# A change to a kernel

A Trainium2 kernel in Tile for eight cores. Each change is traced through the code before it is run; then its result is given, and at the end why.

## The inputs

From the reference program:

~~~python
kernel_name = 'mk_flamingo_gated_d1_seqx_r8_21f7b5'
~~~

The reference program's inputs, by name, type and shape, before any split over the cores:

~~~text
x: bfloat16 [64, 64, 256]
ctx_2048: bfloat16 [64, 64, 256]
g_xattn: bfloat16 [1]
g_ffn: bfloat16 [1]
L0_xattn_Wq: bfloat16 [256, 256]
L0_xattn_Wk: bfloat16 [256, 256]
L0_xattn_Wv: bfloat16 [256, 256]
L0_ffn_w_gate: bfloat16 [1024, 256]
L0_ffn_w_up: bfloat16 [1024, 256]
L0_ffn_w_down: bfloat16 [256, 1024]
~~~

## The kernel

This version passes the check below.

~~~python
import math
import ml_dtypes
import numpy as np
from concourse import bass_isa, mybir
from concourse.kernels.custom_comms.operand import get_peer_info
from concourse.libnrt import ArmIdentity
BF = mybir.dt.bfloat16
F32 = mybir.dt.float32
ALU = mybir.AluOpType
ACT = mybir.ActivationFunctionType
CORES = ("core_a", "core_b", "hbm")
N_ARMS = 128
def input_shard_spec():
    return {
        "x": (CORES, None, None),
        "ctx_2048": (CORES, None, None),
        "L0_ffn_w_gate": (CORES, None),
        "L0_ffn_w_up": (CORES, None),
        "L0_ffn_w_down": (None, CORES),
    }
def _constants():
    p = np.arange(128)
    ones8 = ((p[:, None] // 8) == (np.arange(32)[None, :] % 16)) * 0.125
    back = [(np.arange(128)[:, None] == 32 * r + (p[None, :] // 8)) for r in range(4)]
    masks = ((p[:, None] // 8) % 4) == np.arange(4)[None, :]
    return np.concatenate([ones8, masks, *back], axis=1).astype(ml_dtypes.bfloat16)
def kernel(tc, ins, outs):
    nc = tc.nc
    x_in, c_in, out = ins["x"], ins["ctx_2048"], outs[0]
    groups = [list(range(8))]
    pa_of = {ArmIdentity(k, n=N_ARMS).logical: ArmIdentity(k, n=N_ARMS).pa for k in range(N_ARMS)}
    with (
        tc.sbuf_pool(name="const", bufs=1) as cp,
        tc.sbuf_pool(name="work", bufs=1) as wp,
        tc.psum_pool(name="psB", bufs=7) as psB,
        tc.psum_pool(name="psW", bufs=1) as psW,
    ):
        def ps(shape, dt, name):
            return psB.tile(shape, dt, tag="B", name=name)
        wall = wp.tile([128, 8, 768], BF, name="wall")
        recv = wp.tile([128, 8, 4, 256], BF, name="recv")
        with tc.collective(replica_groups=groups, shared_outs=[wall[:], recv[:]], sems=4) as cc:
            x = wp.tile([128, 4, 256], BF, name="x")
            ctx = wp.tile([128, 4, 256], BF, name="ctx")
            wq = wp.tile([128, 2, 256], BF, name="wq")
            wkv = wp.tile([128, 2, 2, 256], BF, name="wkv")
            wgu = wp.tile([128, 2, 256], BF, name="wgu")
            wd = wp.tile([128, 2, 128], BF, name="wd")
            cons = cp.tile([128, 36 + 512], BF, name="cons")
            gg = cp.tile([128, 2], BF, name="gg")
            table = nc.inline_tensor(_constants(), name="own_consts")
            xr = x_in[:, :, :].rearrange("(t b) n d -> (b n) t d", b=2)
            cr = c_in[:, :, :].rearrange("(t b) n d -> (b n) t d", b=2)
            nc.scalar.preload_act_table_set("natural_log_exp_and_others")
            nc.sync.dma_start(x[:, 0:2, :], xr[:, 0:2, :])
            nc.scalar.dma_start(wkv[:, 0], ins["L0_xattn_Wk"][:, :].rearrange("(p two) i -> p two i", two=2))
            nc.sync.dma_start(wkv[:, 1], ins["L0_xattn_Wv"][:, :].rearrange("(p two) i -> p two i", two=2))
            nc.scalar.dma_start(ctx[:, 0:2, :], cr[:, 0:2, :])
            nc.sync.dma_start(wq[:], ins["L0_xattn_Wq"][:, :].rearrange("(o p) i -> p o i", p=128))
            nc.sync.dma_start(ctx[:, 2:4, :], cr[:, 2:4, :])
            nc.sync.dma_start(x[:, 2:4, :], xr[:, 2:4, :])
            nc.sync.dma_start(cons[:, 0:548], table[:, 0:548])
            nc.sync.dma_start(gg[:, 1:2], ins["g_ffn"][None, :].to_broadcast([128, 1]))
            nc.sync.dma_start(wgu[:, 0, :], ins["L0_ffn_w_gate"][:, :])
            nc.sync.dma_start(wgu[:, 1, :], ins["L0_ffn_w_up"][:, :])
            nc.sync.dma_start(wd[:], ins["L0_ffn_w_down"][:, :].rearrange("(o p) i -> p o i", p=128))
            nc.sync.dma_start(gg[:, 0:1], ins["g_xattn"][None, :].to_broadcast([128, 1]))
            zeros = cp.tile([128, 512], BF, name="zeros")
            nc.vector.memset(zeros[:], 0.0)
            ident = cp.tile([128, 128], BF, name="ident")
            nc.gpsimd.memset(ident[:], 1.0)
            nc.gpsimd.affine_select(out=ident[:], in_=ident[:], pattern=[[-1, 128]], compare_op=ALU.is_equal,
                                    fill=0.0, base=0, channel_multiplier=1)
            ident = ident[:]
            ones8 = cons[:, 0:32]
            ones_col = cp.tile([128, 1], BF, name="ones_col")
            nc.gpsimd.memset(ones_col[:], 1.0)
            ones_col = ones_col[:]
            euler = cp.tile([128, 1], F32, name="euler")
            negone = cp.tile([128, 1], F32, name="negone")
            back = [cons[:, 36 + r * 128 : 164 + r * 128] for r in range(4)]
            masks = cp.tile([128, 4], F32, name="masks")
            tg = cp.tile([128, 2], F32, name="tg")
            eps = cp.tile([128, 1], F32, name="eps")
            neghalf = cp.tile([128, 1], F32, name="neghalf")
            nc.gpsimd.memset(neghalf[:], -0.5)
            nc.gpsimd.memset(eps[0:64, :], 1e-6)
            nc.gpsimd.memset(eps[64:128, :], 1e-11)
            epsvar = cp.tile([128, 64], BF, name="epsvar")
            nc.gpsimd.memset(epsvar[:], 1e-6 / 256)
            epsvar = epsvar[:]
            vbt = wp.tile([128, 4, 32, 9], BF, name="vb")
            nc.gpsimd.memset(vbt[:], 1.0)
            nc.gpsimd.tensor_copy(masks[:], cons[:, 32:36])
            nc.gpsimd.memset(euler[:], math.e)
            nc.gpsimd.memset(negone[:], -1.0)
            steps = {}
            def step(f):
                steps[f.__name__.rstrip("_")] = f
                return f
            def move(eng, dst, src):
                (eng.copy if eng is nc.scalar else eng.tensor_copy)(dst, src)
            def scaled(eng, dst, src, col):
                if eng is nc.scalar:
                    eng.activation(dst, src, ACT.Copy, scale=col)
                else:
                    eng.tensor_scalar(dst, src, col, None, ALU.mult)
            def rsqrt(dst, src, e, tmp):
                nc.scalar.activation(tmp, src, ACT.Ln, bias=e)
                nc.scalar.activation(dst, tmp, ACT.Exp, scale=-0.5)
            def halves(h):
                return slice(h * 256, (h + 1) * 256)
            P = {}
            warm = psW.tile([128, 512], F32, name="warm")
            @step
            def fill(n):
                for c0 in range(0, n, 512):
                    c = min(512, n - c0)
                    nc.tensor.matmul(warm[:, 0:c], zeros[:, 0:128], zeros[:, 0:c], start=True, stop=True)
            st = wp.tile([128, 4, 6], F32, name="st")
            mv = wp.tile([128, 4, 2], F32, name="mv")
            xc_t = wp.tile([128, 4, 256], BF, name="xc")
            @step
            def bn(h):
                for t in (h * 2, h * 2 + 1):
                    nc.vector.bn_stats(st[:, t, :], x[:, t, :])
                for t in (h * 2, h * 2 + 1):
                    nc.vector.bn_aggr(mv[:, t, :], st[:, t, :])
            @step
            def xn(h):
                for t in (h * 2, h * 2 + 1):
                    nc.vector.tensor_scalar(xc_t[:, t, :], x[:, t, :], mv[:, t, 0:1], None, ALU.subtract)
            cTt = wp.tile([128, 2, 512], BF, name="cT")
            xTt = wp.tile([128, 2, 512], BF, name="xT")
            wT = {w: wp.tile([128, 2, 256], BF, name=w + "T") for w in ("wq", "wk", "wv")}
            def transposed(key, blocks):
                P[key] = pt = ps([128, 1024], BF, key)
                for i, b in enumerate(blocks):
                    nc.tensor.transpose(pt[:, i * 128 : (i + 1) * 128], b, ident)
            def token_blocks(src, h):
                return [src[:, t, ib * 128 : (ib + 1) * 128] for ib in range(2) for t in (h * 2, h * 2 + 1)]
            def weight_blocks(src):
                return [src(ob)[:, ib * 128 : (ib + 1) * 128] for ib in range(2) for ob in range(2)]
            def untile(key, dst, eng):
                move(eng, dst, P[key][:, 0:512].rearrange("p (a b) -> p a b", a=2))
            @step
            def tc_(h):
                transposed("tc%d" % h, token_blocks(ctx, h))
            @step
            def tx(h):
                transposed("tx%d" % h, token_blocks(xc_t, h))
            @step
            def cT(h, eng):
                untile("tc%d" % h, cTt[:, :, halves(h)], eng)
            @step
            def xT(h, eng):
                untile("tx%d" % h, xTt[:, :, halves(h)], eng)
            xsq = wp.tile([128, 2, 512], BF, name="xsq")
            @step
            def xq(h, eng):
                if eng is nc.scalar:
                    eng.activation(xsq[:, :, halves(h)], xTt[:, :, halves(h)], ACT.Square)
                else:
                    eng.tensor_tensor(xsq[:, :, halves(h)], xTt[:, :, halves(h)], xTt[:, :, halves(h)], ALU.mult)
            steps["twk"] = lambda: transposed("twk", weight_blocks(lambda ob: wkv[:, ob, 0, :]))
            steps["twv"] = lambda: transposed("twv", weight_blocks(lambda ob: wkv[:, ob, 1, :]))
            steps["twq"] = lambda: transposed("twq", weight_blocks(lambda ob: wq[:, ob, :]))
            steps["wkT"] = lambda eng: untile("twk", wT["wk"][:], eng)
            steps["wvT"] = lambda eng: untile("twv", wT["wv"][:], eng)
            steps["wqT"] = lambda eng: untile("twq", wT["wq"][:], eng)
            steps["tge"] = lambda: nc.scalar.activation(tg[:], gg[:], ACT.Exp, scale=2.0)
            def gate():
                nc.vector.tensor_scalar(tg[:], tg[:], 1.0, None, ALU.add)
                nc.vector.reciprocal(tg[:], tg[:])
                nc.vector.tensor_scalar(tg[:], tg[:], -2.0, 1.0, ALU.mult, ALU.add)
            steps["tg"] = gate
            mine = wp.tile([128, 768], BF, name="mine")
            @step
            def tf():
                P["tf"] = pt = ps([128, 1024], BF, "tffn")
                for wi in range(2):
                    for ib in range(2):
                        nc.tensor.transpose(pt[:, (wi * 2 + ib) * 128 : (wi * 2 + ib + 1) * 128],
                                            wgu[:, wi, ib * 128 : (ib + 1) * 128], ident)
                for o in range(2):
                    nc.tensor.transpose(pt[:, (4 + o) * 128 : (5 + o) * 128], wd[:, o, :], ident)
            @step
            def mi(eng):
                move(eng, mine[:, 0:512], P["tf"][:, 0:512])
                scaled(eng, mine[:, 512:768], P["tf"][:, 512:768], tg[:, 1:2])
            def share_weights():
                cc.remote_dma_broadcast_einops(wall[:], mine[:], remote_sem=cc.sems[0], repeat="R p f -> S p R f")
                cc.wait_inc(cc.sems[0], 16, acquire=[wall[:]])
            steps["wall"] = share_weights
            knt = wp.tile([128, 2, 512], BF, name="kn")
            qnt = wp.tile([128, 2, 512], BF, name="qn")
            qm = wp.tile([128, 2, 4, 512], BF, name="qm")
            raw = wp.tile([128, 2, 2, 512], BF, name="raw")
            sq = wp.tile([128, 2, 2, 512], BF, name="sq")
            lnq = wp.tile([128, 2, 256], F32, name="lnq")
            rstd_t = wp.tile([128, 2, 256], BF, name="rstd")
            for c, name in enumerate("kq"):
                def proj(h, c=c):
                    P[c, h] = p = ps([128, 512], F32, "kq")
                    w, rhs = ((wT["wk"], cTt), (wT["wq"], xTt))[c]
                    for ft in range(2):
                        for ib in range(2):
                            nc.tensor.matmul(p[:, ft * 256 : (ft + 1) * 256], w[:, ib, ft * 128 : (ft + 1) * 128],
                                             rhs[:, ib, halves(h)], start=ib == 0, stop=ib == 1)
                def square(h, c=c):
                    nc.scalar.activation(sq[:, h, c, :], P[c, h][:], ACT.Square)
                def keep(h, eng, c=c):
                    move(eng, raw[:, h, c, :], P[c, h][:])
                def headsums(h, c=c):
                    if ("ss", h) not in P:
                        P["ss", h] = ps([128, 256], F32, "ss")
                    ss = P["ss", h]
                    if c == 1:
                        for ib in range(2):
                            nc.tensor.matmul(ss[64:128, :], epsvar, xsq[:, ib, halves(h)], start=ib == 0, stop=False,
                                             skip_group_check=True)
                    for ft in range(2):
                        r0 = c * 64 + ft * 32
                        nc.tensor.matmul(ss[r0 : r0 + 32, :], ones8, sq[:, h, c, ft * 256 : (ft + 1) * 256],
                                         start=c == 0, stop=True, skip_group_check=True)
                def spread(h, c=c):
                    P["rb", c, h] = rb = ps([128, 512], F32, "rb")
                    for ft in range(2):
                        nc.tensor.matmul(rb[:, ft * 256 : (ft + 1) * 256], back[c * 2 + ft], rstd_t[:, h, :],
                                         start=True, stop=True)
                def normed(h, c=c):
                    nc.vector.tensor_tensor(
                        (knt, qnt)[c][:, :, halves(h)], raw[:, h, c, :].rearrange("p (f n) -> p f n", f=2),
                        P["rb", c, h][:].rearrange("p (f n) -> p f n", f=2), ALU.mult)
                for suffix, f in zip("psrhbn", (proj, square, keep, headsums, spread, normed)):
                    steps[name + suffix] = f
            @step
            def rstd(h):
                rsqrt(rstd_t[:, h, :], P["ss", h][:], eps[:], lnq[:, h, :])
            @step
            def m(h, j, eng):
                scaled(eng, qm[:, :, j, halves(h)], qnt[:, :, halves(h)], masks[:, j : j + 1])
            @step
            def pv(h):
                P["pv", h] = p = ps([128, 2, 256], F32, "pv")
                wv = wT["wv"]
                for t in range(2):
                    c0 = h * 256 + t * 128
                    for ib in range(2):
                        nc.tensor.matmul(p[:, t, 0:128], cTt[:, ib, c0 : c0 + 128], wv[:, ib, 0:128],
                                         start=ib == 0, stop=ib == 1)
                    for b in range(2):
                        for ib in range(2):
                            nc.tensor.matmul(p[(1 - b) * 64 : (2 - b) * 64, t, 128:256],
                                             cTt[:, ib, c0 + b * 64 : c0 + b * 64 + 64], wv[:, ib, 128:256],
                                             start=ib == 0, stop=ib == 1)
            @step
            def vb(t, eng):
                scaled(eng, vbt[:, t, :, 0:8], P["pv", t // 2][:, t % 2, :].rearrange("p (h d) -> p h d", d=8), tg[:, 0:1])
            ex = wp.tile([128, 4, 4, 4, 2, 64], BF, name="ex")
            on = wp.tile([128, 4, 256], BF, name="on")
            x2 = wp.tile([128, 4, 256], BF, name="x2")
            rec = wp.tile([128, 4, 32], F32, name="rec")
            @step
            def S(t, g):
                P["s", t, g] = ps([128, 512], F32, "s")
                scores_into(P["s", t, g], t, g)
            def scores_into(sp, t, g):
                for ft in range(2):
                    for b in range(2):
                        tok = slice(t * 128 + b * 64, t * 128 + b * 64 + 64)
                        r = (b + ft) % 2
                        nc.tensor.matmul(
                            sp[r * 64 : (r + 1) * 64, :].rearrange("p (j f n) -> p j f n", j=4, f=2)[:, :, ft, :],
                            knt[g * 32 : (g + 1) * 32, ft, tok], qm[g * 32 : (g + 1) * 32, ft, :, tok],
                            start=True, stop=True, skip_group_check=True)
            @step
            def E(t, g):
                nc.scalar.activation(ex[:, t, g].rearrange("p j f n -> p (j f n)"), P["s", t, g][:], ACT.Exp, scale=8.0**-0.5)
            @step
            def M(t, g):
                if g == 0:
                    P["po", t] = [ps([128, 16, 9], F32, "po") for _ in range(2)]
                attend(t, g)
            def attend(t, g):
                for j in range(4):
                    for ft in range(2):
                        i = g * 4 + j
                        for b in range(2):
                            r = (b + ft) % 2
                            rows = slice(r * 64, (r + 1) * 64)
                            nc.tensor.matmul(P["po", t][ft][b * 64 : (b + 1) * 64, i, :], ex[rows, t, g, j, ft, :],
                                             vbt[rows, t, ft * 16 + i, :], start=True, stop=True)
            @step
            def pr(t):
                for ft in range(2):
                    nc.vector.reciprocal(rec[:, t, ft * 16 : (ft + 1) * 16], P["po", t][ft][:, :, 8])
            @step
            def pn(t):
                for ft in range(2):
                    nc.vector.tensor_tensor(
                        on[:, t, ft * 128 : (ft + 1) * 128].rearrange("p (h d) -> p h d", d=8), P["po", t][ft][:, :, 0:8],
                        rec[:, t, ft * 16 : (ft + 1) * 16].unsqueeze(2).to_broadcast([128, 16, 8]), ALU.mult)
            steps["px"] = lambda t: nc.vector.tensor_tensor(x2[:, t, :], on[:, t, :], x[:, t, :], ALU.add)
            xmt = wp.tile([128, 4, 256], BF, name="xm")
            xn2 = wp.tile([128, 2, 512], BF, name="xn2")
            hid = wp.tile([128, 8, 512], BF, name="hid")
            res = wp.tile([128, 4, 256], BF, name="res")
            st2 = wp.tile([128, 4, 6], F32, name="st2")
            mv2 = wp.tile([128, 4, 2], F32, name="mv2")
            rs2 = wp.tile([128, 4], F32, name="rs2")
            act = wp.tile([128, 4, 2, 512], BF, name="act")
            steps["pb"] = lambda t: nc.vector.bn_stats(st2[:, t, :], x2[:, t, :])
            steps["pa"] = lambda t: nc.vector.bn_aggr(mv2[:, t, :], st2[:, t, :])
            steps["pe"] = lambda t: nc.vector.tensor_scalar(rs2[:, t : t + 1], mv2[:, t, 1:2], 1e-5, None, ALU.add)
            steps["pw"] = lambda t: nc.gpsimd.tensor_tensor(rs2[:, t : t + 1], rs2[:, t : t + 1], neghalf[:], ALU.pow)
            steps["xm"] = lambda t: nc.vector.tensor_scalar(
                xmt[:, t, :], x2[:, t, :], mv2[:, t, 0:1], rs2[:, t : t + 1], ALU.subtract, ALU.mult)
            @step
            def tm(t):
                P["tm", t] = ps([128, 2, 128], BF, "tm")
                flip(t)
            def flip(t):
                for ib in range(2):
                    nc.tensor.transpose(P["tm", t][:, ib, :], xmt[:, t, ib * 128 : (ib + 1) * 128], ident)
            steps["xt"] = lambda t: nc.vector.tensor_copy(xn2[:, :, t * 128 : (t + 1) * 128], P["tm", t][:])
            steps["tab"] = lambda: nc.scalar.preload_act_table_set("silu_and_others")
            def hidden(t, r, c):
                for k in range(4):
                    for ib in range(2):
                        c0 = c * 256 + ib * 128
                        nc.tensor.matmul(P["gu", c, t, r][:, k * 128 : (k + 1) * 128], wall[:, r * 4 + k, c0 : c0 + 128],
                                         xn2[:, ib, t * 128 : (t + 1) * 128], start=ib == 0, stop=ib == 1)
            for c, name in enumerate("GU"):
                def new_hidden(t, r, c=c):
                    P["gu", c, t, r] = ps([128, 512], F32, "gu")
                    hidden(t, r, c)
                steps[name] = new_hidden
            steps["L"] = lambda t, r: nc.scalar.activation(act[:, t, r, :], P["gu", 0, t, r][:], ACT.Silu)
            steps["H"] = lambda t, r: nc.vector.tensor_tensor(
                hid[:, r * 4 : r * 4 + 4, t * 128 : (t + 1) * 128], P["gu", 1, t, r][:].rearrange("p (k n) -> p k n", k=4),
                act[:, t, r, :].rearrange("p (k n) -> p k n", k=4), ALU.mult)
            @step
            def O(t):
                P["o", t] = p = ps([128, 256], F32, "pd")
                for o in range(8):
                    nc.tensor.matmul(p[:], hid[:, o, t * 128 : (t + 1) * 128], wall[:, o, 512:768], start=o == 0, stop=o == 7)
            steps["R"] = lambda t: nc.vector.tensor_tensor(res[:, t, :], P["o", t][:], x2[:, t, :], ALU.add)
            steps["send"] = lambda *tiles: send(1 + max(0, tiles[-1] - 1), list(tiles))
            squares, over = act[:, 0:2], act[:, 2, 0, :]
            count = wp.tile([128, 1], BF, name="count")
            flag = wp.tile([1, 1], mybir.dt.int32, name="flag")
            @step
            def fa(h, c):
                v = (knt, qnt)[c][:, :, halves(h)]
                nc.gpsimd.tensor_tensor(squares[:, h, c, :].rearrange("p (f n) -> p f n", f=2), v, v, ALU.mult)
            @step
            def fb():
                P["ms"] = p = ps([128, 512], F32, "ms")
                for h in range(2):
                    for c in range(2):
                        for ft in range(2):
                            r0 = c * 64 + ft * 32
                            nc.tensor.matmul(p[r0 : r0 + 32, halves(h)], ones8, squares[:, h, c, ft * 256 : (ft + 1) * 256],
                                             start=True, stop=True, skip_group_check=True)
            @step
            def fc():
                with nc.allow_low_precision("only whether the count is zero matters"):
                    nc.vector.tensor_scalar(over, P["ms"][:], 2.0, 0.0, ALU.is_gt, ALU.add, accum_out=count[:])
            @step
            def fp():
                P["count"] = p = ps([128, 8], F32, "count")
                nc.tensor.matmul(p[0:1, 0:1], count[:], ones_col, start=True, stop=True)
            @step
            def fd():
                nc.vector.tensor_copy(flag[:], P["count"][0:1, 0:1])
            @step
            def fl():
                P["bad"] = nc.values_load(
                    flag[0:1, 0:1], skip_runtime_bounds_check_because="it is only compared with 0",
                    engines=(mybir.EngineType.Pool,))
            g1 = wp.tile([128, 8192], F32, name="g1")
            g2 = wp.tile([128, 9216], F32, name="g2")
            g3 = wp.tile([128, 72, 2, 64], BF, name="g3")
            gk = wp.tile([128, 128], F32, name="gk")
            gv = wp.tile([128, 16, 9], F32, name="gv")
            gr = wp.tile([128, 8], F32, name="gr")
            gs = g1[:, 0:1024].rearrange("p (h n) -> p h n", n=64)
            gm = g2[:, 0:2048].rearrange("p (b h n) -> p b h n", b=2, n=64)
            gx = g2[:, 2048:4096].rearrange("p (b h n) -> p b h n", b=2, n=64)
            g1h = g1[:].bitcast(BF).rearrange("p (f n) -> p f n", n=128)
            g2h = g2[:].bitcast(BF)[:, 0:16384].rearrange("p (f n) -> p f n", n=128)
            bands = [slice(0, 64), slice(64, 128)]
            def fold(ap, w):
                while w > 1:
                    w //= 2
                    nc.gpsimd.tensor_tensor(ap[:, :, 0:w], ap[:, :, 0:w], ap[:, :, w : 2 * w], ALU.add)
            def on_every_partition(src):
                nc.gpsimd.tensor_tensor(g1h, ident.unsqueeze(2).to_broadcast([128, 128, 128]),
                                        src.unsqueeze(1).to_broadcast([128, 128, 128]), ALU.mult)
                nc.gpsimd.partition_all_reduce(g2h, g1h, 128, bass_isa.ReduceOp.add)
            def diagonal(ap, n):
                nc.gpsimd.tensor_tensor(ap, ap, ident.unsqueeze(1).to_broadcast([128, n, 128]), ALU.mult)
                fold(ap, 128)
            def attend_again(t, ft):
                tok = slice(t * 128, t * 128 + 128)
                on_every_partition(knt[:, ft, tok])
                diagonal(g2h, 128)
                nc.gpsimd.tensor_copy(gk[:], g2h[:, :, 0])
                on_every_partition(qnt[:, ft, tok])
                for b, rows in enumerate(bands):
                    nc.gpsimd.tensor_tensor(
                        g1[rows, 0:8192].rearrange("p (f n) -> p f n", n=64), g2h[rows, :, b * 64 : b * 64 + 64],
                        gk[rows, :].unsqueeze(2).to_broadcast([64, 128, 64]), ALU.mult)
                g4 = g1[:, 0:8192].rearrange("p (h d n) -> p h d n", d=8, n=64)
                fold(g4, 8)
                nc.gpsimd.memset(gx, -3e38)
                for b, rows in enumerate(bands):
                    nc.gpsimd.tensor_copy(gx[rows, b], g4[rows, :, 0, :])
                nc.gpsimd.partition_all_reduce(gm, gx, 128, bass_isa.ReduceOp.max)
                for b, rows in enumerate(bands):
                    nc.gpsimd.tensor_tensor(gs[rows], gx[rows, b], gm[rows, b], ALU.subtract)
                flat = g1[:, 0:1024]
                nc.gpsimd.tensor_scalar(flat, flat, 8.0**-0.5, None, ALU.mult)
                nc.gpsimd.tensor_tensor(flat, euler[:].to_broadcast([128, 1024]), flat, ALU.pow)
                v = vbt[:, t, 0:16, :]
                if ft == 1:
                    for rows, other in zip(bands, bands[::-1]):
                        nc.gpsimd.tensor_copy(gv[rows], vbt[other, t, 16:32, :])
                    v = gv[:]
                for hh in range(2):
                    h8 = slice(hh * 8, hh * 8 + 8)
                    for b, rows in enumerate(bands):
                        nc.gpsimd.tensor_tensor(
                            g3[rows, :, b, :].rearrange("p (h d) n -> p h d n", d=9),
                            gs[rows, h8, :].unsqueeze(2).to_broadcast([64, 8, 9, 64]),
                            v[rows, h8, :].unsqueeze(3).to_broadcast([64, 8, 9, 64]), ALU.mult)
                    nc.gpsimd.partition_all_reduce(g2[:], g3[:].rearrange("p f b n -> p (f b n)"), 128, bass_isa.ReduceOp.add)
                    o3 = g2[:].rearrange("p (f n) -> p f n", n=128)
                    diagonal(o3, 72)
                    o4 = o3[:, :, 0].rearrange("p (h d) -> p h d", d=9)
                    nc.gpsimd.tensor_tensor(gr[:], o4[:, :, 8], negone[:].to_broadcast([128, 8]), ALU.pow)
                    nc.gpsimd.tensor_tensor(
                        on[:, t, ft * 128 + hh * 64 : ft * 128 + hh * 64 + 64].rearrange("p (h d) -> p h d", d=8),
                        o4[:, :, 0:8], gr[:].unsqueeze(2).to_broadcast([128, 8, 8]), ALU.mult)
            @step
            def guard(h):
                with tc.If(P["bad"] > 0):
                    nc.gpsimd.memset(g3[:], 0.0)
                    for t in range(2 * h, 2 * h + 2):
                        for ft in range(2):
                            attend_again(t, ft)
                    pair = slice(2 * h, 2 * h + 2)
                    w = g1[:, 0:512].rearrange("p (t i) -> p t i", t=2)
                    nc.gpsimd.tensor_tensor(x2[:, pair, :], on[:, pair, :], x[:, pair, :], ALU.add)
                    nc.gpsimd.tensor_copy(w, x2[:, pair, :])
                    fold(w, 256)
                    nc.gpsimd.tensor_scalar(mv2[:, pair, 0], w[:, :, 0], 1.0 / 256, None, ALU.mult)
                    nc.gpsimd.tensor_tensor(w, x2[:, pair, :], mv2[:, pair, 0:1].to_broadcast([128, 2, 256]), ALU.subtract)
                    nc.gpsimd.tensor_tensor(w, w, w, ALU.mult)
                    fold(w, 256)
                    nc.gpsimd.tensor_scalar(rs2[:, pair], w[:, :, 0], 1.0 / 256, 1e-5, ALU.mult, ALU.add)
            orr = out[:, :, :].rearrange("(r t b) n d -> (b n) r t d", r=8, b=2)
            first = [True]
            def send(sem, tiles):
                hs = slice(tiles[0], tiles[-1] + 1)
                for arm in tc.SwitchCoreId([mybir.EngineType.Pool, mybir.EngineType.SP], n=N_ARMS):
                    rank = arm.logical % 8
                    if rank != 0:
                        peer = get_peer_info(arm.pa, pa_of[arm.logical - rank])
                        cc.remote_dma(
                            recv[:, rank, hs, :], res[:, hs, :], remote_sem=cc.sems[sem],
                            pid=peer.peer_pid, routing_id=peer.peer_routing_id, dma_engine_mask=peer.peer_dma_mask)
                    else:
                        total = sum(
                            bin(get_peer_info(pa_of[arm.logical + r], arm.pa).peer_dma_mask).count("1") for r in range(1, 8))
                        cc.wait_inc(cc.sems[sem], total, acquire=[recv[:, :, hs, :]])
                        nc.sync.dma_start(orr[:, 0, hs, :], res[:, hs, :])
                        for t in tiles:
                            nc.sync.dma_start(orr[:, 1:8, t, :], recv[:, 1:8, t, :])
            V, A = nc.vector, nc.scalar
            E = mybir.EngineType
            order = """
                fill:3072 bn0 xn0 twk tc0 twq cT0.V tx0 wkT.A wqT.A bn1 tc1 kp0 cT1.V twv xT0.A qp0 xn1 xq0.V kp1 ks0
                wvT.V qs0 tx1 xT1.V kh0 tge qh0 ks1 rstd0 pv0 qp1 tg xq1.V kr0.V vb1.V vb0.V qb0 kh1 qr0.A kb0 qn0 qs1
                kr1.A qr1.A kn0 m03.V tf m02.V qh1 m01.V pv1 m00.V rstd1 qb1 S00 mi.V S01 kb1 fa01 E00 qn1 kn1 fill:512
                S11 S02 m12.V S03 fa00 m13.V fa11 E01 S10 m11.V M00 E02 M01 fill:128 M02 S12 E03 E10 wall E11 M03 m10.V
                vb2.V fa10 S30 E12 pr0 S13 pn0 fb M10 E13 E30 M11 fc px0 M12 M13 fp S32 S20 S31 vb3.V pb0 fd fl pr1 E32
                fill:512 pn1 E31 S33 M30 S21 pa0 px1 E33 S23 S22 M31 pe0 pb1 pa1 M32 pe1 guard0 pw0 pw1 E20 M33 xm0 tm0
                pr3 xt0 xm1 E21 pn3 px3 M20 E22 M21 M22 G01 E23 M23 G00 tm1 pr2 pb3 pn2 tab pa3 px2 L01 xt1 U01 G10 pb2
                U00 pe3 L00 G11 pa2 U10 pe2 guard1 H01 pw3 H00 xm3 L10 L11 pw2 xm2 U11 O0 H10 H11 tm3 R0 O1 tm2 xt3 G30
                G31 R1 send01 xt2 G21 L30 L31 L21 U31 U30 H31 G20 L20 H30 U21 U20 H21 H20 O3 O2 R3 send3 R2 send2
            """
            with tc.manual_schedule(engines={E.PE, E.Activation, E.DVE}):
                for step in order.split():
                    name, _, where = step.partition(".")
                    name, _, cols = name.partition(":")
                    head = name.rstrip("0123456789")
                    idx = [int(c) for c in name[len(head) :]]
                    args = idx + ([{"V": V, "A": A}[where]] if where else []) + ([int(cols)] if cols else [])
                    steps[head](*args)
~~~

## The check

Each version is built for the chip and then run in the instruction-level simulator with its race detector on. The run must end, and the outputs must be finite and agree with the reference within bounds. A version can fail by a data race, a semaphore race, a deadlock, NaN or inf, wrong values, a read of memory that it has not written, or a refusal by the build. The simulator fills memory that was never written with NaN and refuses most reads of bytes that still belong to an earlier tile. Tile gives a tile its slot at its first write; tiles of one tag take their slots in the order in which the code first writes them, while other ready work may be reordered; a deadlock over slots is found when the kernel is built.

## Change 1, to the kernel above

~~~diff
--- before.py
+++ after.py
@@ -483,9 +483,9 @@
             order = """
                 fill:3072 bn0 xn0 twk tc0 twq cT0.V tx0 wkT.A wqT.A bn1 tc1 kp0 cT1.V twv xT0.A qp0 xn1 xq0.V kp1 ks0
                 wvT.V qs0 tx1 xT1.V kh0 tge qh0 ks1 rstd0 pv0 qp1 tg xq1.V kr0.V vb1.V vb0.V qb0 kh1 qr0.A kb0 qn0 qs1
-                kr1.A qr1.A kn0 m03.V tf m02.V qh1 m01.V pv1 m00.V rstd1 qb1 S00 mi.V S01 kb1 fa01 E00 qn1 kn1 fill:512
+                kr1.A qr1.A kn0 m03.V tf m02.V qh1 m01.V pv1 S00 S01 m00.V rstd1 qb1 mi.V kb1 fa01 E00 qn1 kn1 fill:512
                 S11 S02 m12.V S03 fa00 m13.V fa11 E01 S10 m11.V M00 E02 M01 fill:128 M02 S12 E03 E10 wall E11 M03 m10.V
-                vb2.V fa10 S30 E12 pr0 S13 pn0 fb M10 E13 E30 M11 fc px0 M12 M13 fp S32 S20 S31 vb3.V pb0 fd fl pr1 E32
+                vb2.V fa10 S30 E12 pr0 S13 pn0 vb3.V fb M10 E13 E30 M11 fc px0 M12 M13 fp S32 S20 S31 pb0 fd fl pr1 E32
                 fill:512 pn1 E31 S33 M30 S21 pa0 px1 E33 S23 S22 M31 pe0 pb1 pa1 M32 pe1 guard0 pw0 pw1 E20 M33 xm0 tm0
                 pr3 xt0 xm1 E21 pn3 px3 M20 E22 M21 M22 G01 E23 M23 G00 tm1 pr2 pb3 pn2 tab pa3 px2 L01 xt1 U01 G10 pb2
                 U00 pe3 L00 G11 pa2 U10 pe2 guard1 H01 pw3 H00 xm3 L10 L11 pw2 xm2 U11 O0 H10 H11 tm3 R0 O1 tm2 xt3 G30
~~~

### Trace

1. The diff has three places, all in the `order` string.
   - Hunk line 1: `S00 S01` move from after `qb1` and `mi.V` to right after `pv1`. They now precede `m00.V`, `rstd1` and `qb1`. Touched: tag "B" PSUM slots, `knt`, `qm`.
   - The same line loses `S00` and `S01` around `mi.V`, and `kb1` follows directly. Touched: the first-write order of tag "B".
   - Hunk line 2: `vb3.V` moves from after `S31` to after `pn0`, before `fb`. Touched: `vbt[:, 3]`, `P["pv", 1]`, and the DVE order around `fc`.

2. Slots of tag "B", 7 in all. The tiles open just before the moved `S00` are counted here.
   - The kq tiles have been read by `ks1`, `kr1`, `qs1` and `qr1`. The rb tiles of half 0 have been read by `qn0` and `kn0`. pv0 has been read by `vb1` and `vb0`.
   - Still open: tffn (until `mi.V`), ss of half 1 (until `rstd1`) and pv1. That makes 3.
   - `S00` and `S01` bring it to 5, the rb of `qb1` to 6 and the rb of `kb1` to 7, even if nothing is released.

   `rstd1` needs none of these later tiles; `mi.V` stands behind `m00.V` on DVE, which waits for `S00` and `S01`, and the two score tiles have room, so both releases can happen. `E00` then frees the first score tile.
   With pv1 and S01 left, `S11 S02 S03` give 5. After `E01` frees one, `S10` gives 5 again, and the two po tiles of `M00` give 7. No cycle over slots follows from the move.

3. What do the moved score matmuls read on the stationary side? The operand is `knt[g * 32 : (g + 1) * 32, ft, tok]`. For t=0, `tok` is 0:64 and then 64:128, inside half 0. `kn0` writes `knt[:, :, 0:256]` and stands before `m03.V`, so both `S00` (partitions 0:32) and `S01` (32:64) find their keys written.

4. What do they read on the moving side? The operand is `qm[g * 32 : (g + 1) * 32, ft, :, tok]`. The `:` in the third place takes all four j, giving 4 × 64 = 256 columns per matmul.
   The writer is `scaled(eng, qm[:, :, j, halves(h)], qnt[:, :, halves(h)], masks[:, j : j + 1])`, one j per step. `m03.V` parses to h=0, j=3; `m02.V` to j=2; `m01.V` to j=1; `m00.V` to j=0. Before the moved `S00`, the string holds `m03.V`, `m02.V` and `m01.V` only. `m00.V` now comes after `S01`.

5. Does anything else write `qm[:, :, 0, 0:256]` earlier? The tile is made by `qm = wp.tile([128, 2, 4, 512], BF, name="qm")` with no memset. The only writer in the code is step `m`. `m10.V` covers columns 256:512 and comes later still. So the j=0 part of half 0 has no writer ahead of the read.

6. Could the scheduler still place `m00.V` first? Dependencies come from the order in which the code issues accesses. A write traced after a read gives an edge from the read to the write. `S00` therefore waits for m03, m02 and m01, and `m00.V` waits for `S00` and `S01`. PE and DVE are also under `tc.manual_schedule`. The order read-then-write is thus enforced, on every schedule and on all cores.

7. The first trip of `S00` is ft=0, b=0, r=0. It writes `sp[0:64, ...]` from `knt[0:32, 0, 0:64]` and `qm[0:32, 0, 0:4, 0:64]`. The block j=0 of 64 columns was never written, and the simulator has it as NaN. The second trip, ft=0, b=1, reads columns 64:128, and the last, ft=1, b=1, does so on plane 1. `S01` repeats this on partitions 32:64.
   The tile owns its slot since `m03.V`, so the build sees an allocated tile, and the fault shows at the read in the run.
   Left alone, `E00` would carry NaN into `ex[:, 0, 0, 0]`, then through `M00` into `on` and `res`. `guard0` does not hide this: it acts on `P["bad"]`, which is formed from `knt` and `qnt` through `squares`, not from `qm`.

8. `vb3.V`: it reads `P["pv", 1][:, 1, :]`, filled by `pv1` a line above, and `tg[:, 0:1]`, which `tg` writes much earlier. `vbt[:, 3, :, 0:8]` is first read by `M30`, after both the old and the new place. On DVE it stands between `pn0` and `fc` and needs nothing from either. It releases pv1 sooner. This move is sound.

9. Ranking: the slot order and `vb3.V` hold. The read of `qm` j=0 by `S00` ahead of `m00.V` is certain on every schedule and comes early in the run. The forecast is a failure on a read of never-written memory. The NaN that would follow downstream is the same fault seen later.

Verdict before the run: it reads memory that it has not written, or goes out of bounds (chance of passing: 3 in 100).

### Result

The version read memory that it had not written, or went out of bounds.

~~~text
concourse.bass_interp.WorkerFailure: Worker process crashed during simulation: 1 (exit code 1), 2 (exit code 1), 3 (exit code 1), 4 (exit code 1), 5 (exit code 1), 6 (exit code 1), 7 (exit code 1), 8 (exit code 1)
Worker 1 raised RuntimeError: Attempt to read data for sbuf tensor qm_169 (id: 39) accessed memory that's partially uninitialized
(The other workers' errors are in this exception's `raised`, and on stderr.)
~~~

## Trying a fix

Steps 4 to 7 found this fault: the message's `qm_169` is the tile `qm`, whose j=0 block `S00` reads before `m00.V`, and all eight workers fail alike. The repair must put `m00.V` ahead of `S00`; `vb3.V` and the early scores can stay.

~~~diff
--- before.py
+++ after.py
@@ -484,5 +484,5 @@
                 fill:3072 bn0 xn0 twk tc0 twq cT0.V tx0 wkT.A wqT.A bn1 tc1 kp0 cT1.V twv xT0.A qp0 xn1 xq0.V kp1 ks0
                 wvT.V qs0 tx1 xT1.V kh0 tge qh0 ks1 rstd0 pv0 qp1 tg xq1.V kr0.V vb1.V vb0.V qb0 kh1 qr0.A kb0 qn0 qs1
-                kr1.A qr1.A kn0 m03.V tf m02.V qh1 m01.V pv1 S00 S01 m00.V rstd1 qb1 mi.V kb1 fa01 E00 qn1 kn1 fill:512
+                kr1.A qr1.A kn0 m03.V tf m02.V qh1 m01.V pv1 m00.V S00 S01 rstd1 qb1 mi.V kb1 fa01 E00 qn1 kn1 fill:512
                 S11 S02 m12.V S03 fa00 m13.V fa11 E01 S10 m11.V M00 E02 M01 fill:128 M02 S12 E03 E10 wall E11 M03 m10.V
                 vb2.V fa10 S30 E12 pr0 S13 pn0 vb3.V fb M10 E13 E30 M11 fc px0 M12 M13 fp S32 S20 S31 pb0 fd fl pr1 E32
~~~

All four j blocks of half 0 are then written before `S00` and `S01`. Tag "B" holds at most tffn, ss, pv1, two score tiles and two rb tiles up to `kb1`, which is exactly 7, and `rstd1` and `mi.V` wait for none of the later ones. `vb3.V` follows `pv1` and `tg` and precedes `M30`. A second fault hidden behind the early crash is the remaining, small risk. Chance of passing: 95 in 100.

The patched version passed the check.

The run confirms that moving `m00.V` ahead of `S00` cures the fault; it was not run on a chip. `S00 S01` still precede `rstd1`, `qb1` and `mi.V`; the patch gives up only their place ahead of `m00.V`, which could also stand earlier, after `qn0`. "all eight workers fail alike" is not shown: all eight processes exited with code 1, but the one error printed is worker 1's. No run tested the `vb3.V` move alone.

## Why change 1 failed

Tile records dependencies as the code issues its accesses: program order decides which write a read depends on, so a read traced first does not wait for a write traced after it. Before the change, all four `m` steps of half 0 stood ahead of both scores in `order`, and that alone protected them, since the tile has no memset.

A chip would be harmed too (not run): the matmul would take whatever bytes lay in `qm`, and `E00`, `M00` and the attention output would be built on them.

The trace in hindsight. The forecast was right, and steps 4 and 5 decided it.

Step 2 holds: `qn0` and `kn0` stand before the moved `S00`, and `qh1` writes into the ss tile that `kh1` opened, so 3 tiles are open there. Its conclusion of no slot cycle agrees with the patched version, which keeps `S00 S01` ahead of `qb1`.

Step 8 has one slip: `pv1` stands two lines of `order` above the new place of `vb3.V`, not "a line above". Its conclusion does not depend on that, and the patched version passes with `vb3.V` there.

The result agrees with step 6: `m00.V` was not placed ahead of the read.

To carry over. When a step is moved earlier in a hand-written schedule, list every slice its operands cover, a full `:` included, and check that each slice's separate writer still comes before it.
